# A change to a kernel

A Trainium2 kernel in raw Bass. Each change is traced through the code before it is run; then its result is given, and at the end why.

## The inputs

From the reference program:

~~~python
kernel_name = 'mk_recurrent_d2_jaxref_r4_5af280'
~~~

The reference program's inputs, by name, type and shape:

~~~text
L0_attn_x: float32 [2, 2048, 256]
L0_attn_W_Q: float32 [256, 256]
L0_attn_W_K: float32 [256, 256]
L0_attn_W_V: float32 [256, 256]
L0_attn_W_o: float32 [256, 256]
L0_ffn_centroids: float32 [8, 256]
L0_ffn_ln_g: float32 [8, 256]
L0_ffn_ln_b: float32 [8, 256]
L0_ffn_w1: float32 [8, 1024, 256]
L0_ffn_b1: float32 [8, 1024]
L0_ffn_w2: float32 [8, 256, 1024]
L0_ffn_b2: float32 [8, 256]
L1_attn_Wqkv: float32 [256, 768]
L1_attn_bqkv: float32 [768]
L1_attn_Wproj: float32 [256, 256]
L1_attn_bproj: float32 [256]
L1_ffn_norm_weight: float32 [256]
L1_ffn_gate_weight: bfloat16 [8, 256]
L1_ffn_gate_bias: bfloat16 [8]
L1_ffn_mlp1_weight: bfloat16 [8, 512, 256]
L1_ffn_mlp1_bias: bfloat16 [8, 512]
L1_ffn_mlp2_weight: bfloat16 [8, 256, 256]
L1_ffn_mlp2_bias: bfloat16 [8, 256]
~~~

## The kernel

This version passes the check below. Parts that the changes do not touch are left out, as marked.

~~~python
from contextlib import ExitStack
import numpy as np
import concourse.bass as bass
from concourse import mybir
F32 = mybir.dt.float32
BF16 = mybir.dt.bfloat16
I32 = mybir.dt.int32
U32 = mybir.dt.uint32
ALU = mybir.AluOpType
ACT = mybir.ActivationFunctionType
AX = mybir.AxisListType
P = 128
D = 256
KD = D // P
H = 16
DH = D // H
HG = 4
NG = H // HG
GW = HG * DH
S = 2048
NB = 2
TS = S // P
NT = NB * TS
NU = NG * NB
NE = 8
# ... lines 26 to 30 left out
CH = 512
CT = CH // P
NC = S // CH
# ... lines 34 to 59 left out
    def sb(self, name, shape, dt=F32, stack=None):
        return (stack or self.stack).enter_context(self.nc.sbuf_tensor(name, shape, dt))
    def ps(self, name, cols, dt=F32, stack=None):
        return (stack or self.stack).enter_context(self.nc.psum_tensor(name, [P, cols], dt))
    def sem(self, name):
        return self.stack.enter_context(self.nc.semaphore(name))
# ... lines 66 to 74 left out
def bc(ap, axis, n):
    ap = ap.unsqueeze(axis)
    shape = list(ap.shape)
    shape[axis] = n
    return ap.to_broadcast(shape)
def load_constants(core, T):
    nc = core.nc
    T.cst = core.sb("cst", [P, C_COLS])
    T.idb = core.sb("idb", [P, P], BF16)
    T.half_id = core.sb("half_id", [P, 2, P], BF16)
    T.half_mask = core.sb("half_mask", [P, 2, P], BF16)
    T.zero = core.sb("zero", [P, D])
    T.idf = T.cst[:, C_ID:C_ID + P]
# ... lines 88 to 115 left out
def norm_project(core, T, L, x_dram, w_dram, X):
# ... lines 117 to 120 left out
    with ExitStack() as st:
        sb = lambda n, s, d=F32: core.sb(f"a{L}_{n}", s, d, st)
        ps = lambda n, c, d=F32: core.ps(f"a{L}_{n}", c, d, st)
        sem = lambda n: core.phase_sem(f"a{L}_{n}")
        w = sb("w", [P, KD, 3 * D])
        bs = [sb(f"bs{k}", [P, NT, 6]) for k in range(2)]
# ... lines 127 to 137 left out
        NV = 2 if L else 1
# ... lines 139 to 162 left out
        if L:
# ... lines 164 to 172 left out
            turned = sem("turned")
# ... lines 174 to 176 left out
        else:
            cent = sb("cent", [P, KD, NE])
            psC = ps("psC", CH)
            scored = sem("scored")
# ... lines 181 to 185 left out
        with nc.Block() as block:
            @block.sync
            def _(sp):
# ... lines 189 to 204 left out
                def store_parts(c, blk):
                    n = NBLK * c + blk
                    sp.wait_ge(low, n + 1)
                    dst = T.qk_dram[batch(c)][blk // KD][
# ... lines 209 to 234 left out
            def _(dve):
# ... lines 236 to 269 left out
                def remainder(c, blk):
                    n = NBLK * c + blk
                    dve.wait_ge(hi, n + 1)
                    if L:
                        dve.tensor_tensor(rest_[n % 2][:, :], rest_[n % 2][:, :], sp_[n % NSP][:, 0, :],
                                          ALU.subtract).then_inc(rest, 1)
# ... lines 276 to 278 left out
                    dve.tensor_tensor(rest_[n % 2][:, :], psQ[n % NQ][:, :], sp_[n % NSP][:, 0, :],
                                      ALU.subtract).then_inc(rest, 1)
                def leave_v(c, half):
# ... lines 282 to 285 left out
                    dst = vs[n % 2][:, :, :, :].rearrange("p g t c -> p t g c")
# ... lines 287 to 290 left out
                    else:
                        dve.tensor_copy(dst, src).then_inc(vleft, 1)
# ... lines 293 to 299 left out
                for c in range(NCK):
# ... lines 301 to 306 left out
                    if L == 0:
# ... lines 308 to 313 left out
                        dve.wait_ge(scored, c + 1)
                        dve.tensor_copy(T.aff[:, CT * c:CT * c + CT, :],
                                        psC[:, 0:CT * NE].rearrange("p (t e) -> p t e", e=NE)).then_inc(aff_left, 1)
# ... lines 317 to 332 left out
            def _(pool):
                def lowest(n):
                    pool.wait_ge(mid, n + 1)
                    pool.tensor_tensor(sp_[n % NSP][:, 2, :], rest_[n % 2][:, :], sp_[n % NSP][:, 1, :],
                                       ALU.subtract).then_inc(low, 1)
                for c in range(NCK):
                    for blk in range(NBLK):
# ... lines 340 to 343 left out
                        pool.wait_ge(turned, n + 1)
# ... lines 345 to 348 left out
                    if L == 0:
# ... lines 350 to 353 left out
                        lo, end = (SLOT0 + 2) * c // NE, (SLOT0 + 2) * (c + 1) // NE
                        pool.dma_start(T.sorted_dram[0].rearrange("(s p) d -> p s d", p=P)[:, lo:end, :],
                                       bc(T.zero[:, :], 1, end - lo)).then_inc(T.cleared[0], 16)
# ... lines 357 to 359 left out
            def _(act):
# ... lines 361 to 363 left out
                def copy_x(c):
                    for k in range(KD):
                        act.wait_ge(transposed, KD * c + k + 1)
                        if c >= 2:
                            act.wait_ge(projected, NBLK * (c - 1))
                            act.wait_ge(vdone, 2 * (c - 1))
                            if L == 0:
                                act.wait_ge(scored, c - 1)
                        act.copy(xT[c % 2][:, k, :], psT[k][:, :]).then_inc(xT_ready, 1)
                def highest(c, blk):
# ... lines 374 to 377 left out
                    act.copy(sp_[n % NSP][:, 0, :], rest_[n % 2][:, :] if L else psQ[n % NQ][:, :]).then_inc(hi, 1)
                def middle(c, blk):
                    n = NBLK * c + blk
                    act.wait_ge(rest, n + 1)
                    act.copy(sp_[n % NSP][:, 1, :], rest_[n % 2][:, :]).then_inc(mid, 1)
                def round_x(c):
                    act.wait_ge(xn_ready, CT * (c + 1))
                    for t in tiles(c):
                        act.activation(T.nf[:, t, :], X[:, t, :], ACT.Copy).then_inc(cast, 1)
                    act.wait_ge(cast, CT * (c + 1))
# ... lines 388 to 420 left out
            def _(pe):
                def transpose_x(c):
                    pe.wait_ge(xn_ready, CT * (c + 1))
# ... lines 424 to 429 left out
                def project(c, blk):
                    n = NBLK * c + blk
                    if L:
                        if n >= NQ:
                            pe.wait_ge(turned, n - NQ + 1)
# ... lines 435 to 454 left out
                def affinity(c):
# ... lines 456 to 461 left out
                    m.then_inc(scored, 1)
# ... lines 463 to 477 left out
def scores_of_layer1(core, T):
# ... lines 479 to 481 left out
    with ExitStack() as st:
        sb = lambda n, s, d=F32: core.sb(f"r_{n}", s, d, st)
        ps = lambda n, c, d=F32: core.ps(f"r_{n}", c, d, st)
        sem = lambda n: core.phase_sem(f"r_{n}")
# ... lines 486 to 501 left out
        copied = sem("copied")
        scored = sem("scored")
        left = sem("left")
        with nc.Block() as block:
# ... lines 506 to 511 left out
            def _(dve):
                dve.sem_inc(left, 2)
                dve.tensor_scalar(ms[:, :], T.ss[:, :], 1.0 / D, EPS, ALU.mult, ALU.add).then_inc(mean_ok, 1)
                dve.wait_ge(std_ok, 1)
                dve.reciprocal(rstd[:, :], std[:, :]).then_inc(rstd_ok, 1)
                dve.wait_ge(rstd_ok, 1)
                dve.wait_ge(tab_in, 48)
                for g in range(NGR + 2):
                    for t in range(G * g, G * g + G) if g < NGR else ():
                        dve.scalar_tensor_tensor(T.nf[:, t, :], T.nf[:, t, :], rstd[:, t:t + 1], nw[:, :],
                                                 ALU.mult, ALU.mult).then_inc(normed, 1)
                    if g >= 2:
                        dve.wait_ge(scored, g + 1)
                        dve.tensor_tensor(lg[:, G * (g - 2):G * (g - 1), :],
                                          psL[g % 2][:, 0:G * NE].rearrange("p (t e) -> p t e", e=NE),
                                          bc(gb[:, :], 1, G), ALU.add).then_inc(left, 1)
# ... lines 528 to 530 left out
            def _(act):
                act.sem_inc(copied, 2)
                act.wait_ge(mean_ok, 1)
                act.activation(std[:, :], ms[:, :], ACT.Sqrt).then_inc(std_ok, 1)
                for g in range(NGR):
                    act.wait_ge(transposed, g + 1)
                    act.wait_ge(scored, g + 1)
                    act.copy(nT[g % 2][:, :], psT[g % 2][:, :]).then_inc(copied, 1)
            @block.tensor
            def _(pe):
                pe.sem_inc(scored, 2)
                pe.wait_ge(tab_in, 48)
                for g in range(NGR + 1):
                    if g < NGR:
                        pe.wait_ge(normed, G * g + G)
                        pe.wait_ge(copied, g + 1)
# ... lines 547 to 552 left out
                    if g:
                        pe.wait_ge(copied, g + 2)
# ... lines 555 to 560 left out
                        m.then_inc(scored, 1)
        core.end_phase()
def route(core, T, L):
    nc = core.nc
    NCH = L + 1
    NV = NCH * NT
    NS = (SLOT1 if L else SLOT0) + 2
    with ExitStack() as st:
        sb = lambda n, s, d=F32: core.sb(f"t{L}_{n}", s, d, st)
        ps = lambda n, c, d=F32: core.ps(f"t{L}_{n}", c, d, st)
        sem = lambda n: core.phase_sem(f"t{L}_{n}")
# ... lines 572 to 588 left out
        psS = ps("psS", 512)
        step = sem("step")
# ... lines 591 to 595 left out
        scattered = sem("scattered")
        k128 = T.cst[:, C_K128:C_K128 + NV]
        slot = T.cst[:, C_SLOT:C_SLOT + NS]
        pick = T.cst[:, C_PICK:C_PICK + NE]
        with nc.Block() as block:
            @block.vector
            def _(dve):
                done = [0]
                def then(ins):
                    done[0] += 1
                    ins.then_inc(step, 1)
                    dve.wait_ge(step, done[0])
# ... lines 608 to 618 left out
                dve.sem_inc(onehot, 1)
# ... lines 620 to 622 left out
                while sh < NV:
                    dst = run[k % 2]
# ... lines 625 to 627 left out
                count = src[:, NV - 1, :]
# ... lines 629 to 631 left out
                while sh < NE:
                    dst = cum[j % 2]
# ... lines 634 to 652 left out
                else:
                    dve.tensor_tensor(ex[:, 0, :], mx[:, 1, :], mx[:, 0, :], ALU.subtract).then_inc(differ, 1)
# ... lines 655 to 670 left out
            if L == 0:
                @block.gpsimd
                def _(pool):
                    pool.wait_ge(placed, 1)
                    scatter(T, L, pool, scattered)
                    pool.wait_ge(scattered, 16 * NV)
# ... lines 677 to 681 left out
def scatter_tile(T, L, pool, v, scattered):
    rows = T.nf[:, v % NT, :] if L else T.X[:, v, :]
    pool.indirect_dma_start(
        out=T.sorted_dram[L], out_offset=bass.IndirectOffsetOnAxis(ap=T.pos[:, v:v + 1], axis=0),
        in_=rows, in_offset=None).then_inc(scattered, 16)
def experts0(core, T):
    nc = core.nc
    with ExitStack() as st:
        sb = lambda n, s, d=F32: core.sb(f"e0_{n}", s, d, st)
        ps = lambda n, c, d=F32: core.ps(f"e0_{n}", c, d, st)
        sem = lambda n: core.phase_sem(f"e0_{n}")
# ... lines 693 to 723 left out
        with nc.Block() as block:
            @block.sync
            def _(sp):
# ... lines 727 to 732 left out
                sp.sem_inc(y_out[0], 16)
                sp.sem_inc(y_out[1], 16)
# ... lines 735 to 747 left out
            def _(dve):
                dve.sem_inc(h_ready, 1)
                dve.sem_inc(y_ready, 1)
# ... lines 751 to 770 left out
            def _(act):
                act.sem_inc(xT_ready, 1)
                act.sem_inc(hT_ready, 1)
# ... lines 774 to 796 left out
            def _(pe):
                pe.sem_inc(x_turned, 2)
                pe.sem_inc(hidden, 2)
                pe.sem_inc(h_turned, 1)
                pe.sem_inc(result, 1)
# ... lines 802 to 841 left out
def experts1(core, T):
    nc = core.nc
    with ExitStack() as st:
        sb = lambda n, s, d=F32: core.sb(f"e1_{n}", s, d, st)
        ps = lambda n, c, d=F32: core.ps(f"e1_{n}", c, d, st)
        sem = lambda n: core.phase_sem(f"e1_{n}")
# ... lines 848 to 883 left out
        step = sem("step")
        rest_ready = sem("rest_ready")
        part2 = sem("part2")
        split = sem("split")
# ... lines 888 to 902 left out
        with nc.Block() as block:
            @block.sync
            def _(sp):
                sp.dma_start(w1[:, :, :, :], T.m1_dram.rearrange("e (k p) f -> p e k f", p=P)).then_inc(tab_in, 16)
                sp.dma_start(b1h[:, :], T.mb1_dram.partition_broadcast(P)).then_inc(tab_in, 16)
                sp.sem_inc(y_out[0], 16)
                sp.sem_inc(y_out[1], 16)
# ... lines 910 to 921 left out
            def _(pool):
# ... lines 923 to 925 left out
                def third(n, u):
                    pool.wait_ge(part2, n + 1)
                    pool.tensor_tensor(parts[u][:, 2], r2[u][:, :, :], parts[u][:, 1], ALU.subtract)\
                        .then_inc(split, 1)
                over_pairs(pool, 0, NP, third)
            @block.vector
            def _(dve):
                dve.sem_inc(clipped, 1)
                pair = psP[:, :].rearrange("p (s f) -> p s f", s=2)
                def activate(n, u):
                    def then(ins, k):
                        ins.then_inc(step, 1)
                        dve.wait_ge(step, 3 * n + k)
# ... lines 939 to 952 left out
            def _(act):
                act.sem_inc(xT_ready, 2)
                act.sem_inc(aT_ready, 1)
                act.sem_inc(y_ready, 2)
# ... lines 957 to 965 left out
                def second(n, u):
                    act.wait_ge(rest_ready, n + 1)
                    act.copy(parts[u][:, 1], r2[u][:, :, :]).then_inc(part2, 1)
# ... lines 969 to 973 left out
                def copy_y(n, u):
                    act.wait_ge(result, n + 2)
                    act.wait_ge(y_out[u], uses(n, u) + 16)
                    act.copy(y[u][:, :, :].rearrange("p s d -> p (s d)"), psY[u][:, :]).then_inc(y_ready, 1)
# ... lines 978 to 988 left out
                def body(n, u):
# ... lines 990 to 1002 left out
            def _(pe):
                pe.sem_inc(x_turned, 2)
                pe.sem_inc(hidden, 2)
                pe.sem_inc(a_turned, 2)
                pe.sem_inc(result, 1)
# ... lines 1008 to 1032 left out
                def turn_a(n, u):
                    pe.wait_ge(split, n + 1)
# ... lines 1035 to 1041 left out
                def layer2(n, u):
# ... lines 1043 to 1045 left out
                    for s, e in enumerate(es):
                        dst = psY[u][:, s * D:s * D + D]
# ... lines 1048 to 1060 left out
                def body(n, u):
# ... lines 1062 to 1071 left out
def combine(core, T, L, O, x_dram, w_dram, out_dram):
    nc = core.nc
    NPAIR = NT // 2
    with ExitStack() as st:
        sb = lambda n, s, d=F32: core.sb(f"c{L}_{n}", s, d, st)
        ps = lambda n, c, d=F32: core.ps(f"c{L}_{n}", c, d, st)
        sem = lambda n: core.phase_sem(f"c{L}_{n}")
# ... lines 1079 to 1097 left out
        psS = [ps(f"psS{v}", 512) for v in range(2)]
# ... lines 1099 to 1102 left out
        step = sem("step")
# ... lines 1104 to 1106 left out
        turned = sem("turned")
# ... lines 1108 to 1121 left out
        with nc.Block() as block:
            @block.sync
            def _(sp):
# ... lines 1125 to 1127 left out
                sp.sem_inc(out[0], 16)
                sp.sem_inc(out[1], 16)
# ... lines 1130 to 1134 left out
                def body(p, w4, left):
# ... lines 1136 to 1157 left out
            def _(dve):
                dve.sem_inc(mixed, RY)
                dve.sem_inc(biased, 2)
                dve.sem_inc(added, RY)
                NSTEP = 3 if L else 2
                def mix(p, w4):
                    v = w4 % 2
                    va, vb, hb = va2[v], vb2[v], hb2[v]
                    def then(ins, k):
                        ins.then_inc(step, 1)
                        if k:
                            dve.wait_ge(step, NSTEP * p + k)
# ... lines 1170 to 1194 left out
                def finish(p, w4):
# ... lines 1196 to 1198 left out
                    scores = psS[v][:, :].rearrange("p (t d) -> p t d", t=2)
                    if L:
                        dve.tensor_tensor(s0[v][:, :, :], scores, bc(bias[:, :], 1, 2), ALU.add).then_inc(biased, 1)
# ... lines 1202 to 1205 left out
                    else:
                        dve.tensor_tensor(s1[v][:, :, :], scores, g[v][:, :, :], ALU.mult).then_inc(biased, 1)
# ... lines 1208 to 1210 left out
                def body(p, w4, left):
# ... lines 1212 to 1215 left out
                if L == 0:
                    dve.wait_ge(alpha_ok, 1)
                    dve.tensor_scalar(be[:, :], al[:, :], -1.0, 1.0, ALU.mult, ALU.add).then_inc(alpha_ok, 1)
# ... lines 1219 to 1224 left out
            def _(act):
                act.sem_inc(oT_ready, 2)
                act.sem_inc(gated, 2)
# ... lines 1228 to 1230 left out
                def stage(p, v):
                    act.wait_ge(turned, p + 1)
                    src = O[:, :, :, :].rearrange("p g t c -> p g (t c)")[:, :, bass.ds(p * (2 * GW), 2 * GW)]
                    act.activation(os_[v][:, :, :].rearrange("p t (g c) -> p g t c", g=NG),
                                   src.rearrange("p g (t c) -> p g t c", t=2), ACT.Copy).then_inc(staged, 1)
                def ahead(p, v):
                    act.wait_ge(turned, p + 3)
                    act.wait_ge(product, p + 1)
                    act.copy(oT[v][:, :, :].rearrange("p t d -> p (t d)"), psT[v][:, :]).then_inc(oT_ready, 1)
# ... lines 1240 to 1242 left out
                def body(p, w4, left):
# ... lines 1244 to 1253 left out
            def _(pe):
                pe.sem_inc(turned, 2)
                pe.sem_inc(product, 2)
                pe.wait_ge(w_in, 32 if L else 16)
                def turn(p, v):
# ... lines 1259 to 1264 left out
                    m.then_inc(turned, 1)
                def body(p, w4, left):
# ... lines 1267 to 1271 left out
                    for t in range(2):
                        for k in range(KD):
                            m = pe.matmul(psS[v][:, t * D:t * D + D], oT[v][:, t, k * P:k * P + P], w[:, k, :],
                                          start=(k == 0), stop=(k == KD - 1))
                    m.then_inc(product, 1)
                turn(0, 0)
                over_pairs(pe, body)
        core.end_phase()
RS = 4
# ... lines 1281 to 1290 stand in the diff
NGROUP = sum(CT * (c + 1) for c in range(NC))
def piece_tiles(c, i4, h, kc):
    return min(CT, CT * (c - kc) + i4 + 1)
AHEAD = [n for n in range(NPIECE) if sum(piece_tiles(*p) for p in PIECES[:n]) >= AHEAD_AT][0]
def chunk_end(c):
    return sum(p[0] <= c for p in PIECES)
def group_number(c, j):
    return CT * c * (c + 1) // 2 + j
def maxima_steps(which, lo, hi):
    out = []
    for n in range(lo, hi):
        out.append(("max", which) + PIECES[n])
        if n + 1 == chunk_end(PIECES[n][0]):
            out.append(("negate", which, PIECES[n][0]))
    return out
def attention_plan(kind):
    if kind == "first":
        return maxima_steps(1, 0, chunk_end(1)) + [("lift", 1, 0), ("lift", 1, 1)]
    groups = [(c, j) for c in range(NC) for j in range(CT * (c + 1))]
# ... lines 1310 to 1313 left out
    def spread(steps, lo, hi):
        weight = [piece_tiles(*s[2:]) if s[0] == "max" else 0 for s in steps]
        total, gone = sum(weight), 0
        for s, w in zip(steps, weight):
            where = lo + (hi - lo) * (gone + w / 2) / total
            slot = max(n for n in range(NGROUP) if at[n] <= where)
            beside[slot].append(s)
            if s[0] == "negate":
                lifts[min(slot + 2, NGROUP - 1)].append(("lift",) + s[1:])
            gone += w
    if kind == "head":
        spread(maxima_steps(0, chunk_end(1), chunk_end(2)), 0, HG * 22)
        spread(maxima_steps(0, chunk_end(2), NPIECE), HG * 22, AHEAD_FROM)
    else:
        spread(maxima_steps(0, AHEAD, NPIECE), 0, AHEAD_FROM)
    if kind != "tail":
        spread(maxima_steps(1, 0, AHEAD), AHEAD_FROM, HG * 134)
    plan = []
    places = ORDER.count("*")
    for n, (c, j) in enumerate(groups):
        done = place = 0
        if n >= LAG:
            value = ("value", 0) + groups[n - LAG]
        else:
            value = None if kind == "head" else ("value", -1) + groups[n - LAG]
        for token in ORDER:
            if token == "*":
                place += 1
                upto = len(beside[n]) * place // places
                plan += beside[n][done:upto]
                done = upto
            elif token == "V":
                if value:
                    plan.append(value)
                plan += lifts[n]
                if j == LAG + 1 and (c or kind != "head"):
                    plan.append(("finish", 0, c - 1) if c else ("finish", -1, NC - 1))
            else:
                plan.append(("open" if token[1] == "m" else "close", c, j, int(token[0])))
        if value and value[3] == CT * (value[2] + 1) - 1:
            plan.append(("take",) + value[1:3])
    if kind == "tail":
        c = NC - 1
        plan += [("value", 0) + g for g in groups[NGROUP - LAG:]] + [("take", 0, c), ("finish", 0, c)]
    return plan
class Plan:
    def __init__(self, kind):
        self.steps, self.score_slot = [], {}
        ns = nm = 0
        for s in attention_plan(kind):
# ... lines 1364 to 1374 stand in the diff
        return self.scores - self.last_s if slot == self.last_s else 1
    def fills_m(self, slot):
        return self.maxima - self.last_m if slot == self.last_m else 1
def attention(core, T, L, O):
    nc = core.nc
# ... lines 1380 to 1385 stand in the diff
        sem = lambda n: core.phase_sem(f"s{L}_{n}")
        raw = [sb(f"raw{u}", [P, TS, GW]) for u in range(2)]
        va = [sb(f"va{u}", [P, TS, HG, 32]) for u in range(2)]
        qX = [sb(f"qX{u}", [P, PAIRS, S], BF16) for u in range(2)]
        kX = [sb(f"kX{u}", [P, PAIRS, S], BF16) for u in range(2)]
        qY = [sb(f"qY{u}", [P, PAIRS, S], BF16) for u in range(2)]
# ... lines 1392 to 1402 stand in the diff
        loaded = [sem(f"loaded{u}") for u in range(2)]
        stack_in = [sem(f"stack_in{u}") for u in range(2)]
        pad_ok = sem("pad_ok")
        staged = sem("staged")
        rowscores = sem("rowscores")
# ... lines 1408 to 1419 stand in the diff
        MAIN = ((0, 0), (0, 1), (1, 0), (1, 1))
        MINOR = ((0, 2), (2, 0))
        SIDE = (slice(0, 64), slice(64, P))
        YROWS = len(MINOR) * DH
        SMALL = (slice(0, YROWS + MR), slice(64, 64 + YROWS + MR))
# ... lines 1425 to 1439 stand in the diff
            @block.sync
            def _(sp):
                def load_unit(m):
                    u = m % 2
                    sp.wait_ge(staged, m + 1)
                    sp.dma_start(raw[u][:, :, :], T.v_dram[m]).then_inc(loaded[u], 16)
                    if m >= 2:
                        sp.wait_ge(valued, NGROUP * (m - 1) + 4)
                    for which, big, small in ((0, qX, qY), (1, kX, kY)):
                        src = T.qk_dram[m % NB][which]
                        for dst, table in ((big, MAIN), (small, MINOR)):
                            for i, parts in enumerate(table):
                                for a in range(2):
                                    r = 64 * a + i * DH
                                    heads = src[parts[which], m // NB * GW:m // NB * GW + GW, :]                                        .rearrange("(b a d) t -> a d b t", a=2, d=DH)[a]
                                    sp.dma_start(dst[u][r:r + DH, :, :], heads).then_inc(stack_in[u], 16)
                def lift(plan, n, base):
                    for step, slot in plan.steps:
                        if step[0] != "lift":
                            continue
                        _, which, c = step
                        m = n + which
                        sp.wait_ge(exped, base + slot + plan.fills_s(slot) + RS)
# ... lines 1463 to 1466 left out
                sp.sem_inc(lift_in[0], LIFT)
                sp.sem_inc(lift_in[1], LIFT)
# ... lines 1469 to 1475 left out
                for i in range(2):
                    sp.wait_ge(lift_in[i], LIFT * (NU * NC // 2 + 1))
            @block.gpsimd
            def _(pool):
                pool.sem_inc(staged, 2)
# ... lines 1481 to 1485 left out
                for u in range(2):
                    for a in range(2):
                        pad(pool.memset(kY[u][MAXROW[a]:MAXROW[a] + MR, :, :], 1.0))
                    pad(pool.memset(va[u][:, :, :, DH:32], 0.0))
                    pad(pool.memset(va[u][:, :, :, DH:DH + 1], 1.0))
                fill = pool.to_reg(0.0)
                todo = list(range(2 * NT)) if L else []
                def stage(m):
                    u = m % 2
                    pool.wait_ge(loaded[u], 16 * (m // 2) + 16)
                    if m >= 2:
# ... lines 1497 to 1514 stand in the diff
                    pool.wait_ge(T.cleared[1], 16)
# ... lines 1516 to 1541 stand in the diff
                            w = P * piece_tiles(c, i4, h, kc)
                            x = pe.matmul(bank[:, 0:w], qX[par][side, h // 2, i * P:i * P + P],
                                          kX[par][side, h // 2, kc * CH:kc * CH + w], start=True, stop=(kc < c))
                            if kc == c:
                                for part in range(2):
                                    x = pe.matmul(bank[:, w - P:w], T.half_id[side, part, :],
                                                  T.half_mask[side, part, :], start=False, stop=(part == 1))
                            x.then_inc(rowscores, plan.fills_m(slot))
                        elif kind == "lift":
                            _, _, c = step
                            pe.wait_ge(max_split, NC * m + c + 1)
                            pe.wait_ge(exped, base_s + slot + 1)
                            dst = psS[slot % RS][:, :].bitcast(BF16)
                            for i4 in range(CT):
                                x = pe.transpose(dst[0:HG * MR, i4 * P:i4 * P + P],
                                                 nmp[c % 2][:, i4, :, :, :].rearrange("p a b r -> p (a b r)"), T.idb[:, :])
                            x.then_inc(scored, plan.fills_s(slot))
                        elif kind in ("open", "close"):
                            _, c, j, h = step
                            opens = kind == "open"
                            if opens:
                                if j == 0 and h == 0:
                                    pe.wait_ge(lift_in[c % 2], LIFT * (NC // 2 * n + c // 2 + 2))
                                pe.wait_ge(exped, base_s + slot + 1)
# ... lines 1566 to 1573 stand in the diff
                            _, _, c, j = step
                            g = group_number(c, j)
                            if j >= CT * c:
                                pe.wait_ge(cut, TS * m + j + 1)
                            else:
                                last = plan.score_slot[c, j, HG - 1]
                                pe.wait_ge(exped, base_s + last + plan.fills_s(last) + RS)
                            if j == 0:
                                pe.wait_ge(taken, NC * m + c + 1)
                                if c == 0:
                                    pe.wait_ge(staged, m + 3)
                            a = first_col(c, j)
                            for h in range(HG):
                                x = pe.matmul(psV[32 * h:32 * h + 32, a:CH], va[par][:, j, h, :],
                                              pr[:, (HG * g + h) % NPB, a:CH],
                                              start=(j == 0), stop=(j == CT * c + CT - 1))
                            x.then_inc(valued, 1)
# ... lines 1591 to 1607 stand in the diff
                        if kind == "lift":
                            _, _, c = step
                            act.wait_ge(scored, base_s + slot + 1)
# ... lines 1611 to 1616 stand in the diff
                            act.copy(osb[:, :], psV[:, :]).then_inc(taken, 1)
                        elif kind == "close":
                            _, c, j, h = step
                            g = group_number(c, j)
                            a = first_col(c, j)
                            act.wait_ge(scored, base_s + slot + 1)
                            if h == 0:
# ... lines 1624 to 1634 stand in the diff
                        if kind == "max":
                            _, _, c, i4, h, kc = step
                            dve.wait_ge(rowscores, base_m + slot + 1)
                            w = P * piece_tiles(c, i4, h, kc)
                            dve.tensor_reduce(piece[:, i4, h, kc:kc + 1], psM[slot % RM][:, 0:w], AX.X, ALU.max,
# ... lines 1640 to 1667 stand in the diff
        core = Core(nc, stack)
        class T:
            pass
        T.cst_dram, T.cos_dram, T.sin_dram = ins["cst"], ins["cos"], ins["sin"]
        T.cent_dram, T.w1_dram, T.w2_dram = ins["cent"], ins["w1"], ins["w2"]
        T.gb0_dram, T.b1_dram, T.b2_dram = ins["gb0"], ins["b1"], ins["b2"]
        T.wqks_dram, T.bqk_dram, T.bv_dram = ins["wqks1"], ins["bqk"], ins["bv"]
        T.bproj_dram = ins["bproj"]
        T.nw_dram, T.gw_dram, T.gb_dram = ins["nw"], ins["gw"], ins["gb"]
        T.m1_dram, T.m2_dram, T.mb1_dram, T.mb2_dram = ins["m1"], ins["m2"], ins["mb1"], ins["mb2"]
        T.qk_dram = [[core.dram(f"qk{b}{i}", [3, D, S], BF16) for i in range(2)] for b in range(NB)]
        T.v_dram = core.dram("v", [NU, P, TS, GW])
        T.xn_dram = core.dram("xn", [NT * P, D])
        x1_dram = core.dram("x1", [NT * P, D])
        T.sorted_dram = [core.dram("sorted0", [(SLOT0 + 2) * P, D]), core.dram("sorted1", [(SLOT1 + 2) * P, D], BF16)]
        T.result_dram = [core.dram("result0", [SLOT0 * P, D]), core.dram("result1", [SLOT1 * P, D])]
        load_constants(core, T)
        T.w1_in = core.sem("w1_in")
        T.w2_in = core.sem("w2_in")
        T.cleared = [core.sem("cleared0"), core.sem("cleared1")]
        T.aff = core.sb("aff", [P, NT, NE])
        T.pos = core.sb("pos", [P, 2 * NT], U32)
        T.eid = core.sb("eid", [P, SLOT1 + 2], I32)
        T.top = core.sb("top", [P, 2, NT])
# ... lines 1692 to 1764 left out
~~~

## The check

Each version is built for the chip and then run in the instruction-level simulator with its race detector on. The run must end, and the outputs must be finite and agree with the reference within bounds. A version can fail by a data race, a semaphore race, a deadlock, NaN or inf, wrong values, a read of memory that it has not written, or a refusal by the build. The simulator fills memory that was never written with NaN and refuses most reads of bytes that still belong to an earlier tile.

## Change 1, to the kernel above

~~~diff
--- before.py
+++ after.py
@@ -1281,10 +1281,10 @@
 RM = 3
 PAIRS = HG // 2
 NPB = 16
-AHEAD_AT = HG * 75
-AHEAD_FROM = HG * 60
-LAG = 2
-ORDER = '0m * 1m 0n 1n 2m 3m 2n 3n * V *'.split()
+AHEAD_AT = HG * 70
+AHEAD_FROM = HG * 64
+LAG = 3
+ORDER = '* 0m 1m * 0n 1n 2m * 3m 2n 3n * V *'.split()
 PIECES = [(c, i4, 2 * p + a, kc) for c in range(NC) for i4 in range(CT) for p in range(PAIRS)
           for kc in range(c + 1) for a in range(2)]
 NPIECE = len(PIECES)
@@ -1364,11 +1364,11 @@
             if s[0] == "open":
                 self.score_slot[s[1:]] = ns
             slot = self.score_slot[s[1:]] if s[0] in ("open", "close") else \
-                nm if s[0] in ("max", "finish", "negate") else ns
+                nm if s[0] in ("max", "negate") else ns
             self.steps.append((s, slot))
             ns += s[0] == "open"
-            ns += s[0] == "lift"
-            nm += s[0] in ("max", "finish")
+            ns += s[0] in ("lift", "finish")
+            nm += s[0] == "max"
         self.last_s, self.last_m = ns - 1, nm - 1
         self.scores, self.maxima = -(-ns // RS) * RS, -(-nm // RM) * RM
     def fills_s(self, slot):
@@ -1380,6 +1380,7 @@
     first, head, body, tail = (Plan(k) for k in ("first", "head", "body", "tail"))
     plan_of = lambda m: head if m == 0 else tail if m == NU - 1 else body
     before_s = lambda m: first.scores + (head.scores + (m - 1) * body.scores if m else 0)
+    before_m = lambda m: first.maxima + (head.maxima + (m - 1) * body.maxima if m else 0)
     with ExitStack() as st:
         sb = lambda n, s, d=F32: core.sb(f"s{L}_{n}", s, d, st)
         ps = lambda n, c, d=F32: core.ps(f"s{L}_{n}", c, d, st)
@@ -1392,11 +1393,11 @@
         kY = [sb(f"kY{u}", [P, PAIRS, S], BF16) for u in range(2)]
         pr = sb("pr", [P, NPB, CH])
         piece = sb("piece", [P, CT, HG, NC])
-        nm = sb("nm", [P, CT, HG])
+        nm = [sb(f"nm{i}", [P, CT, HG]) for i in range(2)]
         nmp = [sb(f"nmp{i}", [P, CT, 2, PAIRS, MR], BF16) for i in range(2)]
         rows = [sb(f"rows{u}", [HG * MR, CH], BF16) for u in range(2)]
         osb = sb("osb", [P, CH])
-        rcp = [sb(f"rcp{i}", [P, CT, HG]) for i in range(2)]
+        turned = [sb(f"turned{i}", [P, CH]) for i in range(2)]
         psM = [ps(f"psM{i}", CH) for i in range(RM)]
         psS = [ps(f"psS{i}", CH) for i in range(RS)]
         psV = ps("psV", CH)
@@ -1408,12 +1409,13 @@
         reduced = sem("reduced")
         row_max = sem("row_max")
         max_split = sem("max_split")
+        rounded = sem("rounded")
         lift_in = [sem(f"lift_in{i}") for i in range(2)]
         scored = sem("scored")
         exped = sem("exped")
         valued = sem("valued")
         taken = sem("taken")
-        rcp_ok = sem("rcp_ok")
+        written = sem("written")
         scattered = sem("scattered")
         cut = sem("cut")
         O2 = O[:, :, :, :].rearrange("p n t c -> p (n t c)")
@@ -1425,15 +1427,10 @@
         MAXROW = (YROWS, 64 + YROWS)
         STACK = 16 * 2 * 2 * NPART
         LIFT = 16 * HG
-        def segments(eng, emit):
-            emit(first, -1, 1, 0, 0)
-            emit(head, 0, 0, first.scores, first.maxima)
-            bs, bm = first.scores + head.scores, first.maxima + head.maxima
-            with eng.Fori(0, NU // 2 - 1) as i:
-                emit(body, 2 * i + 1, 1, 2 * body.scores * i + bs, 2 * body.maxima * i + bm)
-                emit(body, 2 * i + 2, 0, 2 * body.scores * i + bs + body.scores,
-                     2 * body.maxima * i + bm + body.maxima)
-            emit(tail, NU - 1, 1, bs + (NU - 2) * body.scores, bm + (NU - 2) * body.maxima)
+        def every_unit(emit):
+            emit(first, -1, 0, 0)
+            for m in range(NU):
+                emit(plan_of(m), m, before_s(m), before_m(m))
         def first_col(c, j):
             return max(0, j - CT * c) * P
         with nc.Block() as block:
@@ -1497,18 +1494,42 @@
                         pool.wait_ge(valued, NGROUP * (m - 1) + 4)
                     pool.tensor_copy(va[u][:, :, :, 0:DH], raw[u][:, :, :].rearrange("p t (h d) -> p t h d", h=HG))\
                         .then_inc(staged, 1)
-                def cut_chunk(m, c):
-                    for j in range(CT * c, CT * (c + 1)):
-                        lo = HG * group_number(c, j) % NPB
-                        a = first_col(c, j)
-                        slot = plan_of(m).score_slot[c, j, HG - 1]
-                        pool.wait_ge(exped, before_s(m) + slot + plan_of(m).fills_s(slot) + RS)
-                        block_ = pr[:, lo:lo + HG, a:a + P]
-                        pool.affine_select(block_, block_, [[0, HG], [1, P]], ALU.is_ge, fill, 0, -1)\
-                            .then_inc(cut, 1)
-                        for v in todo[:4]:
-                            scatter_tile(T, L, pool, v, scattered)
-                        del todo[:4]
+                def emit(plan, n, base_s, base_m):
+                    for step, slot in plan.steps:
+                        kind, which = step[0], step[1]
+                        m = n + which if kind not in ("open", "close") else n
+                        if kind == "close":
+                            _, c, j, h = step
+                            if h < HG - 1 or j < CT * c:
+                                continue
+                            lo = HG * group_number(c, j) % NPB
+                            a = first_col(c, j)
+                            pool.wait_ge(exped, base_s + slot + plan.fills_s(slot) + RS)
+                            block_ = pr[:, lo:lo + HG, a:a + P]
+                            pool.affine_select(block_, block_, [[0, HG], [1, P]], ALU.is_ge, fill, 0, -1)\
+                                .then_inc(cut, 1)
+                            for v in todo[:4]:
+                                scatter_tile(T, L, pool, v, scattered)
+                            del todo[:4]
+                            if (c, j) == (1, 2 * CT - 1) and 1 <= m < NU - 1:
+                                stage(m + 1)
+                        elif kind == "negate":
+                            _, _, c = step
+                            g = NC * m + c
+                            pool.wait_ge(row_max, g + 1)
+                            nm_ = nm[c % 2][:, :, :].rearrange("p t (b a) -> p t a b", a=2)
+                            pool.tensor_copy(nmp[c % 2][:, :, :, :, 0], nm_).then_inc(rounded, 1)
+                            pool.wait_ge(rounded, g + 1)
+                            pool.tensor_tensor(nmp[c % 2][:, :, :, :, 1], nm_, nmp[c % 2][:, :, :, :, 0], ALU.subtract)\
+                                .then_inc(max_split, 1)
+                        elif kind == "finish":
+                            _, _, c = step
+                            pool.wait_ge(exped, base_s + slot + plan.fills_s(slot) + RS)
+                            view = turned[c % 2][:, :].rearrange("p (t h w) -> p t h w", t=CT, h=HG)
+                            dst = O2[:, m * (TS * GW) + c * CT * GW:m * (TS * GW) + (c + 1) * CT * GW]\
+                                .rearrange("p (t h d) -> p t h d", t=CT, h=HG)
+                            pool.tensor_tensor(dst, view[:, :, :, 0:DH], view[:, :, :, DH:DH + 1].to_broadcast([P, CT, HG, DH]),
+                                               ALU.divide).then_inc(written, 1)
                 stage(0)
                 stage(1)
                 if L:
@@ -1516,26 +1537,22 @@
                 else:
                     pool.dma_start(T.sorted_dram[1].rearrange("(s p) d -> p s d", p=P),
                                    bc(T.zero[:, 0:D // 2].bitcast(BF16), 1, SLOT1 + 2)).then_inc(T.cleared[1], 16)
-                for m in range(NU):
-                    for c in range(NC):
-                        cut_chunk(m, c)
-                        if c == 1 and 1 <= m < NU - 1:
-                            stage(m + 1)
+                every_unit(emit)
                 if L:
                     pool.wait_ge(scattered, 16 * 2 * NT)
             @block.tensor
             def _(pe):
                 pe.sem_inc(valued, 4)
                 pe.wait_ge(pad_ok, 8)
-                def emit(plan, n, u, base_s, base_m):
+                def emit(plan, n, base_s, base_m):
                     for step, slot in plan.steps:
                         kind, which = step[0], step[1]
-                        par = (u + which) % 2
-                        m = n + which
+                        m = n + which if kind not in ("open", "close") else n
+                        par = m % 2
                         if kind == "max":
                             _, _, c, i4, h, kc = step
                             if (c, i4, h, kc) == (0, 0, 0, 0):
-                                pe.wait_ge(stack_in[par], STACK // 2 * (m - par) + STACK)
+                                pe.wait_ge(stack_in[par], STACK * (m // 2 + 1))
                             pe.wait_ge(reduced, base_m + slot + 1)
                             bank, side = psM[slot % RM], SIDE[h % 2]
                             i = CT * c + i4
@@ -1566,8 +1583,8 @@
                             a = first_col(c, j)
                             rows_ = (SIDE if opens else SMALL)[h % 2]
                             kk, qq = (kX, qX) if opens else (kY, qY)
-                            x = pe.matmul(psS[slot % RS][:, a:CH], kk[u][rows_, h // 2, j * P:j * P + P],
-                                          qq[u][rows_, h // 2, c * CH + a:c * CH + CH], start=opens, stop=not opens)
+                            x = pe.matmul(psS[slot % RS][:, a:CH], kk[par][rows_, h // 2, j * P:j * P + P],
+                                          qq[par][rows_, h // 2, c * CH + a:c * CH + CH], start=opens, stop=not opens)
                             if not opens:
                                 x.then_inc(scored, plan.fills_s(slot))
                         elif kind == "value":
@@ -1591,17 +1608,17 @@
                         elif kind == "finish":
                             _, _, c = step
                             pe.wait_ge(taken, NC * m + c + 2)
-                            pe.wait_ge(reduced, base_m + slot + 1)
+                            pe.wait_ge(exped, base_s + slot + 1)
                             for i4 in range(CT):
-                                x = pe.transpose(psM[slot % RM][:, i4 * P:i4 * P + P], osb[:, i4 * P:i4 * P + P],
+                                x = pe.transpose(psS[slot % RS][:, i4 * P:i4 * P + P], osb[:, i4 * P:i4 * P + P],
                                                  T.idf)
-                            x.then_inc(rowscores, plan.fills_m(slot))
-                segments(pe, emit)
+                            x.then_inc(scored, plan.fills_s(slot))
+                every_unit(emit)
             @block.scalar
             def _(act):
                 act.sem_inc(exped, RS)
                 act.sem_inc(taken, 1)
-                def emit(plan, n, u, base_s, base_m):
+                def emit(plan, n, base_s, base_m):
                     for step, slot in plan.steps:
                         kind, which = step[0], step[1]
                         m = n + which
@@ -1611,6 +1628,12 @@
                             act.wait_ge(lift_in[c % 2], LIFT * (NC // 2 * m + c // 2 + 1))
                             act.copy(rows[c % 2][:, :], psS[slot % RS][:, :].bitcast(BF16)[0:HG * MR, 0:CH])\
                                 .then_inc(exped, plan.fills_s(slot))
+                        elif kind == "finish":
+                            _, _, c = step
+                            act.wait_ge(scored, base_s + slot + 1)
+                            if NC * m + c >= 2:
+                                act.wait_ge(written, NC * m + c - 1)
+                            act.copy(turned[c % 2][:, :], psS[slot % RS][:, :]).then_inc(exped, plan.fills_s(slot))
                         elif kind == "take":
                             _, _, c = step
                             act.wait_ge(valued, NGROUP * m + group_number(c, CT * (c + 1)) + 4)
@@ -1624,11 +1647,11 @@
                                 act.wait_ge(valued, NGROUP * n + g + 1)
                             act.activation(pr[:, (HG * g + h) % NPB, a:CH], psS[slot % RS][:, a:CH],
                                            ACT.Exp, scale=float(DH) ** -0.5).then_inc(exped, plan.fills_s(slot))
-                segments(act, emit)
+                every_unit(emit)
             @block.vector
             def _(dve):
                 dve.sem_inc(reduced, RM)
-                def emit(plan, n, u, base_s, base_m):
+                def emit(plan, n, base_s, base_m):
                     for step, slot in plan.steps:
                         kind, which = step[0], step[1]
                         m = n + which
@@ -1640,28 +1663,11 @@
                                               negate=True).then_inc(reduced, plan.fills_m(slot))
                         elif kind == "negate":
                             _, _, c = step
-                            g = NC * m + c
                             last = slot - 1
                             dve.wait_ge(reduced, base_m + last + plan.fills_m(last) + RM)
-                            dve.tensor_reduce(nm[:, :, :], piece[:, :, :, 0:c + 1], AX.X, ALU.min)\
+                            dve.tensor_reduce(nm[c % 2][:, :, :], piece[:, :, :, 0:c + 1], AX.X, ALU.min)\
                                 .then_inc(row_max, 1)
-                            dve.wait_ge(row_max, 2 * g + 1)
-                            nm_ = nm[:, :, :].rearrange("p t (b a) -> p t a b", a=2)
-                            dve.tensor_copy(nmp[c % 2][:, :, :, :, 0], nm_).then_inc(row_max, 1)
-                            dve.wait_ge(row_max, 2 * g + 2)
-                            dve.tensor_tensor(nmp[c % 2][:, :, :, :, 1], nm_, nmp[c % 2][:, :, :, :, 0], ALU.subtract)\
-                                .then_inc(max_split, 1)
-                        elif kind == "finish":
-                            _, _, c = step
-                            dve.wait_ge(rowscores, base_m + slot + 1)
-                            view = psM[slot % RM][:, 0:CH].rearrange("p (t h w) -> p t h w", t=CT, h=HG)
-                            dve.reciprocal(rcp[c % 2][:, :, :], view[:, :, :, DH]).then_inc(rcp_ok, 1)
-                            dve.wait_ge(rcp_ok, NC * m + c + 1)
-                            dst = O2[:, bass.ds(m * (TS * GW) + c * CT * GW, CT * GW)]
-                            dve.tensor_tensor(dst.rearrange("p (t h d) -> p t h d", t=CT, h=HG),
-                                              view[:, :, :, 0:DH], bc(rcp[c % 2][:, :, :], 3, DH), ALU.mult)\
-                                .then_inc(reduced, plan.fills_m(slot))
-                segments(dve, emit)
+                every_unit(emit)
         core.end_phase()
 def build(nc, ins, out):
     with ExitStack() as stack:
~~~

### Trace

1. Diff in order.
 - Constants: `AHEAD_AT` 300→280, `AHEAD_FROM` 240→256, `LAG` 2→3, and `ORDER` gains a `*`.
 - `Plan`: `finish` takes a score slot (psS) instead of a maxima slot (psM).
 - `before_m` is new.
 - Buffers: `nm` is doubled, `rcp` goes, `turned[2]` ([P,512] F32) arrives.
 - Semaphores: `rounded` and `written` arrive, `rcp_ok` goes.
 - `segments` with its `Fori` becomes the Python loop `every_unit`.
 - Pool: `cut_chunk` becomes an `emit` with cuts, the nmp split, and the finish division.
 - PE: `par` comes from m, the `stack_in` threshold is rewritten, finish transposes into psS.
 - Act: new finish copy psS→`turned`.
 - DVE: negate shrinks to one reduce, finish goes.

2. Sizes: CH=512, CT=4, NC=4, TS=16, NU=8, and NGROUP=4+8+12+16=40. Chunk c has groups j in 0..4(c+1)-1, so c=0 has j=0..3, c=1 has 0..7, c=2 has 0..11, c=3 has 0..15.

3. Slot order on psS. For one group, the opens take s, s+1, s+2, s+3 in head order and the closes follow 0,1,2,3. Lifts and finishes fall at `V`, after all four closes, so they take s+4 onward. Act therefore increments `exped` in slot order. Starting at RS=4, slot k done gives 4+k+1; PE's `exped >= base_s + slot + 1` means slot-4 is done. At a plan's end the last slot pads to a multiple of 4. With one real slot in the last row (pad 3), exped before it is 4+base_s-4 = base_s, below base_s+1, so bank 0 is guarded. The pool's wait `base_s + slot + fills_s(slot) + RS` matches the value after that slot's copy.

4. `stack_in` threshold: old STACK//2*(m-par)+STACK; with par=m%2 and m=5: 2·STACK+STACK=3·STACK; new: STACK*(2+1). Equal.

5. Does doubled `nm` suffice? DVE writes `nm[c%2]` for g+2 with only a wait on `reduced`, while Pool reads it for g. The path is: Pool `max_split` g+1 → PE lift of g (`pe.wait_ge(max_split, NC*m+c+1)`) → PE's later maxima for g+2 → `rowscores` → DVE's maxima → negate. It holds if lift g stands before the last maximum of g+2 in the plan. In `first`, negates 0 and 1 come, then both lifts, then head's chunk 2. Elsewhere a lift trails its negate by two group slots, while the chunks between weigh at least 40+104 or 168. Chunk 3's negate ends near 256; the next unit's c=1 negate needs 144 more. Ordered. The same chain, with matmuls completing in program order as the Trainium skill's TensorE page states, covers Pool overwriting `nmp[c%2]` after PE's transposes.

6. `piece`: after negate reads it, the next max writes it on the same DVE with no `row_max` wait now. It is a write after a read on one strict FIFO; the Trainium skill's warning concerns read-after-write. The read of `piece` keeps its wait on `reduced`. This leaves some doubt about a detector, but no shown fault.

7. Value steps with LAG 3. `pr` holds 16 rows, four groups. Act's close of group g waits `valued >= 40n+g+1`; with the seed 4 this asks for g-3 values, through group g-4. PE issues value g-4 in iteration g-1, before it needs group g. No cycle. For carried values (`which=-1`) the groups are (3,13),(3,14),(3,15), all j≥12, so the `cut` branch is used and the next plan's `score_slot` is not consulted. `cut >= 16m+j+1` agrees with one cut per diagonal block.

8. Take and finish placement. The last value of chunk c comes LAG groups later, at j=2 of the following chunk, and the take follows it there. The finish is placed by `if j == LAG + 1 and (c or kind != "head")`, now j == 4. For c=1, j=4 exists: ("finish",0,0). For c=2: ("finish",0,1). For c=3: ("finish",0,2). For c=0, the branch meant to give ("finish",-1,NC-1), does j=4 exist? By step 2, j stops at 3. So that branch never fires. Under LAG=2, j=3 existed and it fired in body and tail.

9. The finish of chunk 3 is thus emitted only by the tail's closing list, for unit 7. Lines 1310 to 1313 are left out, but the loop `enumerate(groups)` and the tested `j` come from the printed `groups` line. No other printed place appends a finish.

10. Does this only leave parts of O unwritten, or does it stop the kernel? Act's finish has `if NC * m + c >= 2: act.wait_ge(written, NC * m + c - 1)`, and `written` is incremented once per Pool finish with no seed.
 - m=0: c=0, c=1 no wait; c=2 waits 1. Count afterwards 3.
 - m=1: c=0 waits 3, has 3. c=1 waits 4, has 4. c=2 waits 5, has 5. Count 6.
 - m=2, c=0: waits 4·2+0-1=7. Only 6 finishes precede it, and the missing (0,3) and (1,3) never come.
 Pool's next increment is for this very finish and waits for `exped` from the copy Act has not issued.

11. Can `written` rise otherwise? Pool increments it only in its finish branch, in plan order, behind that `exped` wait. So Act blocks for ever in unit 2; PE then stops on `exped` after at most four more psS slots, DVE stops for want of `rowscores`, and Pool stays at its wait. `load_unit` cannot help.

12. Remaining places. PE finish waits `taken >= NC*m+c+2`; seed 1 plus takes, and takes are emitted for all chunks (c=3's via which -1 at j=2), so this is met. The `osb` reuse after a missing finish is harmless in itself. The division on Pool reads only SBUF (`turned`), which fits the rule that GpSimd has no PSUM. `turned` adds 4 KiB per partition less small items; the total cannot be formed. `stage(m+1)` at (1,7) of unit m waits for values of unit m-1, which are already issued by PE.

13. Weighing: unwritten chunk-3 columns of O would give a read of memory that it has not written, but only if the attention phase ended. The circular wait at unit 2, chunk 0 is certain on every schedule and comes before any reader of O. The `piece` reuse is only a faint possibility. The forecast is a hang: Act waits for `written` 7 with 6 available.

Verdict before the run: it deadlocks (chance of passing: 3 in 100).

### Result

The version was refused by the build.

~~~text
AssertionError: tensor_tensor on nc.gpsimd: divide with in0 dt.float32, in1 dt.float32 and out dt.float32 has no Pool-engine datapath: with a floating-point out the Pool engine runs only pow, or add, subtract and mult on floating-point inputs (neuron-cc: NCC_IBIR766 "the Pool engine only supports pow/add/subtract/mult for float TensorTensor", or NCC_IXCG966 / NCC_IXCG083 when in0 is a 32- or 64-bit integer); use nc.vector.tensor_tensor
  line 1475, in attention: @block.gpsimd
  line 1540, in _: every_unit(emit)
  line 1433, in every_unit: emit(plan_of(m), m, before_s(m), before_m(m))
  line 1531, in emit: pool.tensor_tensor(dst, view[:, :, :, 0:DH], view[:, :, :, DH:DH + 1].to_broadcast([P, CT, HG, DH]),
~~~

## Trying a fix

The message refuses `pool.tensor_tensor(dst, ..., ALU.divide)` in Pool's new finish: with float32 inputs and output, Pool runs only pow, add, subtract and mult. Change 1 set this off by replacing DVE's `reciprocal` and `mult` with that divide; step 12 checked only its memory. A repair must supply the quotient through legal operations. A short `dve.reciprocal` from `turned` into restored `rcp`, signalled by `rcp_ok`, keeps the large product on Pool and psM free of finishes. No other printed Pool call divides. The refusal also hid the hang of steps 8 to 11: `j == LAG + 1` is 4, absent from chunk 0's j=0..3. The carried take ends iteration j=2, so `j == LAG` places every finish directly after it.

~~~diff
--- before.py
+++ after.py
@@ -1347,5 +1347,5 @@
                     plan.append(value)
                 plan += lifts[n]
-                if j == LAG + 1 and (c or kind != "head"):
+                if j == LAG and (c or kind != "head"):
                     plan.append(("finish", 0, c - 1) if c else ("finish", -1, NC - 1))
             else:
@@ -1399,4 +1399,5 @@
         osb = sb("osb", [P, CH])
         turned = [sb(f"turned{i}", [P, CH]) for i in range(2)]
+        rcp = [sb(f"rcp{i}", [P, CT, HG]) for i in range(2)]
         psM = [ps(f"psM{i}", CH) for i in range(RM)]
         psS = [ps(f"psS{i}", CH) for i in range(RS)]
@@ -1417,4 +1418,5 @@
         taken = sem("taken")
         written = sem("written")
+        rcp_ok = sem("rcp_ok")
         scattered = sem("scattered")
         cut = sem("cut")
@@ -1525,10 +1527,10 @@
                         elif kind == "finish":
                             _, _, c = step
-                            pool.wait_ge(exped, base_s + slot + plan.fills_s(slot) + RS)
+                            pool.wait_ge(rcp_ok, NC * m + c + 1)
                             view = turned[c % 2][:, :].rearrange("p (t h w) -> p t h w", t=CT, h=HG)
                             dst = O2[:, m * (TS * GW) + c * CT * GW:m * (TS * GW) + (c + 1) * CT * GW]\
                                 .rearrange("p (t h d) -> p t h d", t=CT, h=HG)
-                            pool.tensor_tensor(dst, view[:, :, :, 0:DH], view[:, :, :, DH:DH + 1].to_broadcast([P, CT, HG, DH]),
-                                               ALU.divide).then_inc(written, 1)
+                            pool.tensor_tensor(dst, view[:, :, :, 0:DH], bc(rcp[c % 2][:, :, :], 3, DH),
+                                               ALU.mult).then_inc(written, 1)
                 stage(0)
                 stage(1)
@@ -1668,4 +1670,9 @@
                             dve.tensor_reduce(nm[c % 2][:, :, :], piece[:, :, :, 0:c + 1], AX.X, ALU.min)\
                                 .then_inc(row_max, 1)
+                        elif kind == "finish":
+                            _, _, c = step
+                            dve.wait_ge(exped, base_s + slot + plan.fills_s(slot) + RS)
+                            view = turned[c % 2][:, :].rearrange("p (t h w) -> p t h w", t=CT, h=HG)
+                            dve.reciprocal(rcp[c % 2][:, :, :], view[:, :, :, DH]).then_inc(rcp_ok, 1)
                 every_unit(emit)
         core.end_phase()
~~~

Pool now multiplies float32 values, and all 32 finishes run in order, so Act's `written` wait is met. `rcp_ok` orders Pool behind both Act's copy and DVE's reciprocal; `written` protects both buffers before reuse. DVE's new `exped` wait follows plan order and closes no cycle. The added buffers cost 128 bytes per partition, and an unseen space total remains a small risk. Reusing `piece` without a DVE wait, and the left-out sync lines, are the larger doubts. Chance of passing: 76 in 100.

The patched version failed with a data race.

~~~text
RaceCondition: Single-core race (core 0)
WRITE(s0_piece) without proper synchronization with prior op READ(s0_piece) which is DVE instruction #457, but this WRITE is only synchronized with DVE instructions through #456.
Prior Instruction I-15937 : DVE TensorReduce wait:S[s0_reduced]>=19 out=[dt.float32@s0_nm0_set:[[16, 128], [1, 16]]] in=[dt.float32@s0_piece_set:[[64, 128], [4, 16], [1, 1]]] op=AluOpType.min axis=AxisListType.X  update:S[s0_row_max]++1
Current Instruction I-15939 : DVE TensorReduce wait:S[s0_rowscores]>=17 out=[dt.float32@s0_piece_set:[[64, 128], [1, 1]]] in=[dt.float32@s0_psM1_set:[[512, 128], [1, 512]]] op=AluOpType.max axis=AxisListType.X negate=True  update:S[s0_reduced]++1
~~~

### A second try, on top of the first

The first fault is gone: the divide no longer stops the build. Another fault, hidden by the refusal, now shows. In the message, DVE instruction #457 is the chunk's `ALU.min` reduce: it waits for `reduced` >= 19, reads `piece` and raises `row_max`. The later `ALU.max` reduce writes `piece` after waiting only for `rowscores` >= 17, which reaches DVE instructions through #456. Step 6 trusted queue order. Change 1 moved the `nmp` split to Pool and deleted DVE's two `row_max` waits, the first of which had covered this read. A repair can restore a completion wait, or put an explicit drain, before any later `piece` write. Negates run in unit and chunk order and each now raises `row_max` once, so the count is `NC * m + c + 1`, placed directly after the reduce to cover every following maximum.

~~~diff
--- before.py
+++ after.py
@@ -1670,4 +1670,5 @@
                             dve.tensor_reduce(nm[c % 2][:, :, :], piece[:, :, :, 0:c + 1], AX.X, ALU.min)\
                                 .then_inc(row_max, 1)
+                            dve.wait_ge(row_max, NC * m + c + 1)
                         elif kind == "finish":
                             _, _, c = step
~~~

DVE waits for its own reduce before issuing another write to `piece`; that reduce depends on no later DVE work, so no cycle is added. Pool still waits for the same `row_max` count. `nm` and `rcp` reuse is ordered through PE's lift and Act's `written` wait respectively. The run stopped early, so a later race, the unit carry-over or the left-out sync lines may still hide a fault, which keeps some risk. Chance of passing: 82 in 100.

The patched version passed the check.

The run confirms that the version patched twice ends with correct outputs and no reported race; it was not run on a chip. The two patches together cure both reported faults for the check. The second patch adds a real wait, but the race report does not show that the two DVE reduces would disturb each other on a chip. The second try credits the reach through #456 to the wait for `rowscores` >= 17. That wait covers only the first 14 maxima, because PE issued the matmul behind it after `reduced` >= 17, with a seed of 3. The reach comes from DVE's own wait for `reduced` >= 19, which covers all 16 maxima of chunk 0. `j == LAG` had no run of its own. It does not place every finish directly after its take: the finish stands at `V` in iteration j=3, behind that iteration's opens, closes and value, and the last finish of unit 7 comes from the tail's closing list. DVE takes back the reciprocal, with a wait on `exped`, and must complete each negate before its next maximum. With two `piece` buffers chosen by `c % 2`, the first maximum of the second chunk after would have to be ordered after the read, and that placement rests on left-out lines of the plan.

## Why change 1 failed

The deciding rule comes from the build's message: with a floating-point output, Pool's `tensor_tensor` has no divide. Before the change DVE took `dve.reciprocal` and multiplied by it, so no engine was asked to divide.

The run of the first patch gives a second rule. The race detector counts an earlier read by DVE as ordered before a later write by DVE only once a wait or an explicit drain covers its completion; place in DVE's queue is not enough. Before the change, `dve.wait_ge(row_max, 2 * g + 1)` supplied that wait before any later write of `piece`.

On a chip. The build refuses this version, so no program exists and nothing reaches a chip.

The trace in hindsight. Step 12 went wrong. It closed the division with "The division on Pool reads only SBUF (`turned`), which fits the rule that GpSimd has no PSUM". The memory was checked, but it was assumed that Pool has the operation. The Pool arithmetic printed elsewhere in this phase is subtract, beside copies, memsets and a select. Nothing shown supported divide there, so it should have stayed an open legality question ahead of any runtime fault.

The ranking in step 13 fails with it, since a build refusal precedes a hang. Steps 8 to 11 hold on a recount: six increments of `written` precede unit 2, and Act asks for 7. No run shows that hang, because the version that has it was never built; the patched version places a finish at j == 3, which chunk 0 has.

Step 6 saw the missing `row_max` wait and set it aside as "no shown fault". The run of the first patch reported exactly that reuse of `piece` as a race. Knowing that the old code waited there was reason to ask what else replaced the wait.

Step 1 miscounts `ORDER`: it goes from three `*` to five, so it gains two and not one, which has no bearing on either reported fault.

To carry over. When a change moves an elementwise operation to the Pool engine, check the ALU operation and its dtypes against what that engine supports, as well as whether the operands avoid PSUM. Settle this before tracing waits, because a refusal by the build comes before any deadlock. Then, for each wait that the move deletes, list every buffer it protected, including those that the same engine reads and later writes.
